# Cross-engine waits around the first-attention values, the routing transposes and the x2 stores in the software-pipelined attention phase

A Trainium2 kernel in raw Bass, reviewed for correctness before it was run.

## The reference

~~~python
import numpy as np
import jax
import jax.numpy as jnp
def _softmax(x, axis=-1):
    return jax.nn.softmax(x, axis=axis)
def _gelu(x):
    return jax.nn.gelu(x, approximate=True)
def _silu(x):
    return jax.nn.silu(x)
def _sigmoid(x):
    return jax.nn.sigmoid(x)
def _layernorm(x, axis=-1, eps=1e-05):
    m = jnp.mean(x, axis=axis, keepdims=True)
    v = jnp.var(x, axis=axis, keepdims=True)
    return (x - m) / jnp.sqrt(v + eps)
def _scatter_add(tgt, idx, src, axis=0):
    return tgt.at[idx].add(src)
def _segment_sum(src, seg, n):
    return jax.ops.segment_sum(src, seg, n)
kernel_name = 'mk_decoder_postln_d1_seqx_r8_459dbf'
def setup_inputs(seed: int=0):
    np.random.seed(seed)
    _w = jnp.asarray
    def _rec_inputs():
        import jax
        import jax.numpy as jnp
        _rk = jax.random.key(seed)
        x = -0.000125 + 0.9999 * jax.random.normal(jax.random.fold_in(_rk, 1), (128, 64, 128), jnp.float32)
        _lenS = 64 - jax.random.randint(jax.random.fold_in(_rk, 7), (128,), 0, max(1, 64 // 4) + 1, jnp.int32)
        _lenS2 = 64 - jax.random.randint(jax.random.fold_in(_rk, 8), (128,), 0, max(1, 64 // 4) + 1, jnp.int32)
        _ctx_1024P = jax.random.normal(jax.random.fold_in(_rk, 11), (128, 16, 128), jnp.float32)
        _ctx_1024c = jax.random.dirichlet(jax.random.fold_in(_rk, 511), 0.3 * jnp.ones((16,), jnp.float32), (128, 64))
        _ctx_1024t = jnp.einsum('bsk,bkd->bsd', _ctx_1024c, _ctx_1024P)
        _ctx_1024t = _ctx_1024t * jax.lax.rsqrt(jnp.mean(jnp.square(_ctx_1024t)) + 1e-12) * 0.953939
        ctx_1024 = -1.52775e-05 + 0.999936 * (_ctx_1024t + 0.3 * jax.random.normal(jax.random.fold_in(_rk, 611), (128, 64, 128), jnp.float32))
        return (x, ctx_1024)
    x, ctx_1024 = _rec_inputs()
    def _L0_attn_setup():
        import jax, jax.numpy as jnp
        import numpy as np
        import math
        D_MODEL = 128
        key = jax.random.key(seed)
        ks = jax.random.split(key, 7)
        B, S, D = (4, 512, D_MODEL)
        s = 0.02
        return {'hidden_states': jax.random.normal(ks[0], (B, S, D), jnp.float32), 'Wq': jax.random.normal(ks[1], (D, D), jnp.float32) * s, 'bq': jnp.zeros((D,), jnp.float32), 'Wk': jax.random.normal(ks[2], (D, D), jnp.float32) * s, 'bk': jnp.zeros((D,), jnp.float32), 'Wv': jax.random.normal(ks[3], (D, D), jnp.float32) * s, 'bv': jnp.zeros((D,), jnp.float32)}
    _L0_attn_all = _L0_attn_setup()
    _L0_attn_in = {k: v for k, v in _L0_attn_all.items() if k in ('Wq', 'bq', 'Wk', 'bk', 'Wv', 'bv')}
    del _L0_attn_all
    def _L0_xattn_setup():
        import jax, jax.numpy as jnp
        import numpy as np
        from math import sqrt
        key = jax.random.key(seed)
        kq, kk, kv = jax.random.split(key, 3)
        B, S, D = (8, 512, 128)
        q = jax.random.normal(kq, (B, S, D), dtype=jnp.float32)
        k = jax.random.normal(kk, (B, S, D), dtype=jnp.float32)
        v = jax.random.normal(kv, (B, S, D), dtype=jnp.float32)
        return {'q': q, 'k': k, 'v': v}
    _L0_xattn_all = _L0_xattn_setup()
    _L0_xattn_in = {k: v for k, v in _L0_xattn_all.items() if k in ()}
    del _L0_xattn_all
    def _L0_ffn_setup():
        import jax, jax.numpy as jnp
        import numpy as np
        B, S, D, F, E, NS, K = (2, 128, 128, 512, 8, 8, 2)
        FS = F // NS
        key = jax.random.key(seed)
        ks = jax.random.split(key, 8)
        scale = 0.02
        return {'hidden_states': jax.random.normal(ks[0], (B, S, D), jnp.float32), 'gate_W': jax.random.normal(ks[1], (E, D), jnp.float32) * scale, 'w1_e': jax.random.normal(ks[2], (E, D, F), jnp.float32) * scale, 'w3_e': jax.random.normal(ks[3], (E, D, F), jnp.float32) * scale, 'w2_e': jax.random.normal(ks[4], (E, F, D), jnp.float32) * scale, 'w1_s': jax.random.normal(ks[5], (NS, D, FS), jnp.float32) * scale, 'w3_s': jax.random.normal(ks[6], (NS, D, FS), jnp.float32) * scale, 'w2_s': jax.random.normal(ks[7], (NS, FS, D), jnp.float32) * scale}
    _L0_ffn_all = _L0_ffn_setup()
    _L0_ffn_in = {k: v for k, v in _L0_ffn_all.items() if k in ('gate_W', 'w1_e', 'w3_e', 'w2_e', 'w1_s', 'w3_s', 'w2_s')}
    del _L0_ffn_all
    return {'x': x, 'ctx_1024': ctx_1024, 'L0_attn_Wq': _L0_attn_in['Wq'], 'L0_attn_bq': _L0_attn_in['bq'], 'L0_attn_Wk': _L0_attn_in['Wk'], 'L0_attn_bk': _L0_attn_in['bk'], 'L0_attn_Wv': _L0_attn_in['Wv'], 'L0_attn_bv': _L0_attn_in['bv'], 'L0_ffn_gate_W': _L0_ffn_in['gate_W'], 'L0_ffn_w1_e': _L0_ffn_in['w1_e'], 'L0_ffn_w3_e': _L0_ffn_in['w3_e'], 'L0_ffn_w2_e': _L0_ffn_in['w2_e'], 'L0_ffn_w1_s': _L0_ffn_in['w1_s'], 'L0_ffn_w3_s': _L0_ffn_in['w3_s'], 'L0_ffn_w2_s': _L0_ffn_in['w2_s']}
def reference(x, ctx_1024, L0_attn_Wq, L0_attn_bq, L0_attn_Wk, L0_attn_bk, L0_attn_Wv, L0_attn_bv, L0_ffn_gate_W, L0_ffn_w1_e, L0_ffn_w3_e, L0_ffn_w2_e, L0_ffn_w1_s, L0_ffn_w3_s, L0_ffn_w2_s):
    import jax
    import jax.numpy as jnp
    def _L0_attn_ref(hidden_states, Wq, bq, Wk, bk, Wv, bv):
        import jax, jax.numpy as jnp
        import numpy as np
        import math
        D_MODEL = 128
        D = hidden_states.shape[-1]
        scale = 1.0 / math.sqrt(D)
        q = hidden_states @ Wq.T + bq
        k = hidden_states @ Wk.T + bk
        v = hidden_states @ Wv.T + bv
        q = jax.nn.softmax(q, axis=-1)
        k = jax.nn.softmax(k, axis=-2) * scale
        v = jax.nn.softmax(v, axis=-2)
        attn = jnp.einsum('bqd,bkd->bqk', q, k)
        out = jnp.einsum('bqk,bkd->bqd', attn, v)
        return out
    def _L0_xattn_ref(q, k, v):
        import jax, jax.numpy as jnp
        import numpy as np
        from math import sqrt
        S = q.shape[1]
        scale = 1.0 / sqrt(S)
        qn = q * scale
        kn = k * scale
        kv_mat = jnp.einsum('bsd,bse->bde', kn, v)
        out = jnp.einsum('bsd,bde->bse', qn, kv_mat)
        return out
    def _L0_ffn_ref(hidden_states, gate_W, w1_e, w3_e, w2_e, w1_s, w3_s, w2_s):
        import jax, jax.numpy as jnp
        import numpy as np
        B, S, D, F, E, NS, K = (2, 128, 128, 512, 8, 8, 2)
        FS = F // NS
        b, s, d = hidden_states.shape
        e = gate_W.shape[0]
        flat = hidden_states.reshape(-1, d)
        T = flat.shape[0]
        logits = (flat @ gate_W.T).astype(jnp.float32)
        probs = jax.nn.softmax(logits, axis=-1)
        top_v, top_i = jax.lax.top_k(probs, K)
        gates = jnp.zeros((T, e), probs.dtype).at[jnp.arange(T)[:, None], top_i].set(top_v)
        g = jax.nn.silu(jnp.einsum('td,edf->etf', flat, w1_e))
        u = jnp.einsum('td,edf->etf', flat, w3_e)
        out_e = jnp.einsum('etf,efd->etd', g * u, w2_e)
        routed = jnp.einsum('te,etd->td', gates, out_e).reshape(b, s, d)
        gs = jax.nn.silu(jnp.einsum('bsd,ndf->nbsf', hidden_states, w1_s))
        us = jnp.einsum('bsd,ndf->nbsf', hidden_states, w3_s)
        shared = jnp.einsum('nbsf,nfd->bsd', gs * us, w2_s) / w1_s.shape[0]
        alpha = 0.5
        return alpha * shared + (1.0 - alpha) * routed
    x = _layernorm(x + _L0_attn_ref(x, L0_attn_Wq, L0_attn_bq, L0_attn_Wk, L0_attn_bk, L0_attn_Wv, L0_attn_bv), axis=-1)
    x = _layernorm(x + _L0_xattn_ref(x, ctx_1024, ctx_1024), axis=-1)
    x = _layernorm(x + _L0_ffn_ref(x, L0_ffn_gate_W, L0_ffn_w1_e, L0_ffn_w3_e, L0_ffn_w2_e, L0_ffn_w1_s, L0_ffn_w3_s, L0_ffn_w2_s), axis=-1)
    return x
_drawn_inputs = setup_inputs
def setup_inputs(seed=0):
    import zlib
    import numpy as np
    out = dict(_drawn_inputs(seed))
    spreads = {'L0_attn_bq': (0.0, 2.0), 'L0_attn_bk': (0.0, 2.0), 'L0_attn_bv': (0.0, 2.0)}
    factors = {'L0_attn_Wq': 48.088,
     'L0_attn_Wk': 57.869,
     'L0_attn_Wv': 54.44,
     'L0_ffn_gate_W': 8.0,
     'L0_ffn_w1_e': 8.0,
     'L0_ffn_w3_e': 8.0,
     'L0_ffn_w2_e': 8.0,
     'L0_ffn_w1_s': 8.0,
     'L0_ffn_w3_s': 8.0,
     'L0_ffn_w2_s': 8.0}
    for name, (base, spread) in spreads.items():
        noise = np.random.default_rng([zlib.crc32(name.encode()), seed]).standard_normal(out[name].shape)
        drawn = base * np.exp(spread * noise) if base else spread * noise
        out[name] = jnp.asarray(drawn.astype(out[name].dtype))
    for name, factor in factors.items():
        out[name] = (out[name] * factor).astype(out[name].dtype)
    return out
~~~

## The kernel before

This version failed with a data race:

~~~text
RaceCondition: Single-core race (core 0)
READ(v1) without proper synchronization with prior op WRITE(v1) which is Activation instruction #408, but this READ is only synchronized with Activation instructions through #407.
Prior Instruction I-1325 : ACT Activation wait:S[vT_ps]>=16 out=[dt.float32@v1_set:[[512, 128], [1, 512]]] in=[dt.float32@bank0_set:[[512, 128], [1, 512]], 0, 1, 0] func=ActivationFunctionType.Copy  update:S[v_ok]++1
Current Instruction I-971 :  PE Matmult wait:S[sa_ok]>=16 out=[dt.float32@bank4_set:[[512, 128], [1, 128]]] in=[dt.float32@v1_set:[[512, 128], [1, 128]], dt.float32@sc_a_set:[[512, 128], [1, 128]]] start_tensor_calc=True stop_tensor_calc=True tile_size=(128, 128) tile_position=(0, 0) 
~~~

Parts that the change does not touch are left out, as marked.

~~~python
from contextlib import ExitStack
import concourse.bass as bass
from concourse import mybir
F32 = mybir.dt.float32
BF16 = mybir.dt.bfloat16
I32 = mybir.dt.int32
U32 = mybir.dt.uint32
ACT = mybir.ActivationFunctionType
ALU = mybir.AluOpType
AX = mybir.AxisListType
ds = bass.ds
P = 128
B, S, D = 128, 64, 128
T = B * S
GT = 4
GN = GT * P
NG = T // GN
NT = T // P
GB = GN // S
E, F, K = 8, 512, 2
FC = F // P
NS, FS = 8, 64
SHARED = E
NB = T * K // P + E
EPS = 1e-5
Q_SCALE = float(D) ** -0.5
X_SCALE = 1.0 / S
ALPHA = 0.5
assert NS * FS == F and NB % 2 == 0 and NG % 2 == 0 and NT <= 256 and 2 * P <= 256 and NB <= 256
class Done:
    def __init__(self, engine, sem, before=0):
        self.engine, self.sem, self.before, self.n = engine, sem, before, 0
    def add(self, instruction):
        self.n += 1
        return instruction.then_inc(self.sem, 1)
    def wait(self):
        self.engine.wait_ge(self.sem, self.before + self.n)
    def link(self, instruction):
        self.add(instruction)
        self.wait()
class Turns:
    def __init__(self, engine, sem, name, first):
        self.engine, self.sem, self.count = engine, sem, engine.alloc_register(name)
        engine.reg_mov(self.count, first)
    def wait(self, value):
        if isinstance(value, int):
            self.engine.wait_ge(self.sem, value)
        else:
            self.engine.wait_ge(self.sem, self.engine.snap(self.count))
            self.engine.reg_add(self.count, self.count, 1)
def over(ap, n):
    return ap.unsqueeze(2).broadcast_to([ap.shape[0], ap.shape[1], n])
def across(ap, n):
    return ap.unsqueeze(1).broadcast_to([ap.shape[0], n, ap.shape[1]])
def decoder(nc, x, ctx, wq, bq, wk, bk, wv, bv, gate_w, w1_e, w3_e, w2_e, w1_s, w3_s, w2_s, out):
    stack = ExitStack()
    with stack:
        def sb(name, shape, dt=F32):
            return stack.enter_context(nc.sbuf_tensor(name, shape, dt))
        def sem(name):
            return stack.enter_context(nc.semaphore(name))
        bank = [stack.enter_context(nc.psum_tensor(f"bank{i}", [P, 512], F32)) for i in range(8)]
        x_rows = x.rearrange("b s d -> (b s) d")
        ctx_rows = ctx.rearrange("b s d -> (b s) d")
        out_rows = out.rearrange("b s d -> (b s) d")
        x2_rows = nc.dram_tensor("x2_rows", (T, D), F32, kind="Internal").ap()
        x2T_cols = nc.dram_tensor("x2T_cols", (D, T), F32, kind="Internal").ap()
        y_rows = nc.dram_tensor("y_rows", (T * K + NB * P, D), F32, kind="Internal").ap()
        def group_rows(rows, g):
            return rows[ds(g * GN, GN), :].rearrange("(j p) d -> p j d", p=P)
        w1 = sb("w1", [P, E + 1, F])
        w3 = sb("w3", [P, E + 1, F])
        w2 = sb("w2", [P, E + 1, FC * D])
        x2_all = sb("x2_all", [P, NT, D])
        ident = sb("ident", [P, P])
        top_v = sb("top_v", [P, NT, 8])
        top_i = sb("top_i", [P, NT, K])
        gates = sb("gates", [P, K, NT])
        src_tab = sb("src_tab", [P, NB], U32)
        dst_tab = sb("dst_tab", [P, NB], U32)
        w_at = sb("w_at", [P, NB], I32)
        minus_half = sb("minus_half", [P, 2 * GT])
        weights_in = sem("weights_in")
        attention(nc, sem, bank, locals())
        routing(nc, sem, bank, locals())
        experts(nc, sem, bank, locals())
        combine(nc, sem, bank, locals())
def attention(nc, sem, bank, m):
    bk, bv, bq, gate_w = m["bk"], m["bv"], m["bq"], m["gate_w"]
    group_rows, x_rows, ctx_rows = m["group_rows"], m["x_rows"], m["ctx_rows"]
    x2_rows, x2T_cols = m["x2_rows"], m["x2T_cols"]
    w1, w3, w2, ident = m["w1"], m["w3"], m["w2"], m["ident"]
    x2_all, top_v, top_i = m["x2_all"], m["top_v"], m["top_i"]
    minus_half, weights_in = m["minus_half"], m["weights_in"]
    stack = ExitStack()
    with stack:
        def sb(name, shape, dt=F32):
            return stack.enter_context(nc.sbuf_tensor(name, shape, dt))
        def pair(name, shape, dt=F32):
            return [sb(f"{name}{n}", shape, dt) for n in range(2)]
        def sems(names):
            return [sem(n) for n in names.split()]
        w_raw = sb("w_raw", [P, 3, D])
        gw_raw = sb("gw_raw", [E, D])
        wT = sb("wT", [P, 3, D])
        gwT = sb("gwT", [P, E])
        bq_row = sb("bq_row", [1, GT, D])
        ones_row = sb("ones_row", [1, P])
        bkv = sb("bkv", [P, 2])
        mask_a = sb("mask_a", [P, P])
        mask_x = sb("mask_x", [P, P])
        x_in = pair("x_in", [P, GT, D])
        x_res = pair("x_res", [P, GT, D])
        c_in = pair("c_in", [P, GT, D])
        xT = sb("xT", [P, GN])
        cT = sb("cT", [P, GN])
        x1T = sb("x1T", [P, GN])
        x2T = pair("x2T", [P, GN])
        eq = sb("eq", [P, GT, D])
        ek = pair("ek", [P, GB, S])
        ev = sb("ev", [P, GB, S])
        qT = pair("qT", [P, GN])
        vn = sb("vn", [P, GB, S])
        v = pair("v", [P, GT, D])
        sc_a = sb("sc_a", [P, GT, P])
        sc_x = sb("sc_x", [P, GT, P])
        y1 = sb("y1", [P, GT, D])
        y2 = sb("y2", [P, GT, D])
        x1 = pair("x1_", [P, GT, D])
        x2 = pair("x2_", [P, GT, D])
        nmax = sb("nmax", [P, GT])
        kvmax = sb("kvmax", [P, 2, GB])
        kvneg = sb("kvneg", [P, 2, GB])
        kvbias = sb("kvbias", [P, 2, GB])
        sums = sb("sums", [P, GT + 2 * GB])
        rsum = pair("rsum", [P, GT + 2 * GB])
        st = pair("st", [P, GT, 6])
        mv = pair("mv", [P, GT, 2])
        ve = pair("ve", [P, GT])
        rs = pair("rs", [P, GT])
        vs = sb("vs", [P, GT, 8])
        ix = sb("ix", [P, GT, 8], U32)
        small_in, consts, wT_ps, wT_ok = sems("small_in consts wT_ps wT_ok")
        x_ld, r_ld, c_ld, stored = (sems(f"{n}0 {n}1") for n in ("x_ld", "r_ld", "c_ld", "stored"))
        xT_ps, xT_ok, q_ps, k_ps, v_ps, qmax_ok, kvmax_ok, kvneg_ok, kvbias_ok = sems(
            "xT_ps xT_ok q_ps k_ps v_ps qmax_ok kvmax_ok kvneg_ok kvbias_ok")
        eq_ok, ek_ok, ev_ok, rqk_ok, rv_ok, vn_ok, qT_ps, qT_ok, vT_ps, v_ok = sems(
            "eq_ok ek_ok ev_ok rqk_ok rv_ok vn_ok qT_ps qT_ok vT_ps v_ok")
        sa_ps, sa_ok, o1_ps, cT_ps, cT_ok, x1T_ps, x1T_ok, sx_ps, sx_ok, o2_ps = sems(
            "sa_ps sa_ok o1_ps cT_ps cT_ok x1T_ps x1T_ok sx_ps sx_ok o2_ps")
        y_ok, st_ok, mv_ok, ve_ok, rs_ok, xn_ok = (
            sems(f"{n}1 {n}2") for n in ("y_ok", "st_ok", "mv_ok", "ve_ok", "rs_ok", "xn_ok"))
        x2T_ps, x2T_ok, l_ps, vs_ok, ix_ok, top_ok = sems("x2T_ps x2T_ok l_ps vs_ok ix_ok top_ok")
        def tiles(b):
            return bank[b][:, :].rearrange("p (j n) -> p j n", j=GT)
        def batches(b):
            return bank[b][:, :].rearrange("p (j n) -> p j n", j=GB)
        def later(g, n):
            return not isinstance(g, int) or g >= n
        def steps(engine, step, first, stages):
            def at_of(j, par, known):
                def at(s):
                    if known is not None and not 0 <= known - s < NG:
                        return None
                    return (j * 2 + par - s, j + (par - s) // 2, (par - s) % 2)
                return at
            for i in range(first):
                step(at_of(i // 2, i % 2, i))
            with engine.Fori(first // 2, NG // 2) as j:
                for par in range(2):
                    step(at_of(j, par, None))
            for i in range(NG, NG + stages - 1):
                step(at_of(i // 2, i % 2, i))
        FIRST, STAGES = 6, 5
        PROJECT, SOFTEN, MIX, CROSS, ROUTE = range(STAGES)
        block = stack.enter_context(nc.Block())
        @block.sync
        def _(sp):
            for n, w in enumerate((m["wq"], m["wk"], m["wv"])):
                sp.dma_start(w_raw[:, n, :], w).then_inc(small_in, 16)
            sp.dma_start(gw_raw[:, :], gate_w).then_inc(small_in, 16)
            for j in range(GT):
                sp.dma_start(bq_row[:, j, :], bq.rearrange("(a n) -> a n", a=1)).then_inc(small_in, 16)
            sp.dma_start(bkv[:, 0:1], bk.rearrange("(n a) -> n a", a=1)).then_inc(small_in, 16)
            sp.dma_start(bkv[:, 1:2], bv.rearrange("(n a) -> n a", a=1)).then_inc(small_in, 16)
            def step(at):
                if now := at(0):
                    g, gj, gp = now
                    if later(g, 2):
                        sp.wait_ge(xT_ps, g - 1)
                    sp.dma_start(x_in[gp][:, :, :], group_rows(x_rows, g)).then_inc(x_ld[gp], 16)
                if now := at(6):
                    g, gj, gp = now
                    sp.wait_ge(xn_ok[1], g + 1)
                    sp.dma_start(group_rows(x2_rows, g), x2[gp][:, :, :]).then_inc(stored[gp], 16)
                    sp.dma_start(x2_all[:, ds(g * GT, GT), :], x2[gp][:, :, :]).then_inc(stored[gp], 16)
                    sp.wait_ge(x2T_ok, g + 1)
                    sp.dma_start(x2T_cols[:, ds(g * GN, GN)], x2T[gp][:, :]).then_inc(stored[gp], 16)
                if now := at(2):
                    g, gj, gp = now
                    if later(g, 2):
                        sp.wait_ge(y_ok[0], g - 1)
                    sp.dma_start(x_res[gp][:, :, :], group_rows(x_rows, g)).then_inc(r_ld[gp], 16)
                if now := at(3):
                    g, gj, gp = now
                    if later(g, 2):
                        sp.wait_ge(o2_ps, g - 1)
                    sp.dma_start(c_in[gp][:, :, :], group_rows(ctx_rows, g)).then_inc(c_ld[gp], 16)
            steps(sp, step, FIRST, 7)
            for par in range(2):
                sp.wait_ge(stored[par], 48 * (NG // 2))
        @block.gpsimd
        def _(pool):
            c = Done(pool, consts)
            c.add(nc.gpsimd.memset(ident[:, :], 0.0))
            c.add(nc.gpsimd.memset(ones_row[:, :], 1.0))
            c.add(nc.gpsimd.memset(minus_half[:, :], -0.5))
            for mask, value in ((mask_a, Q_SCALE), (mask_x, X_SCALE)):
                c.add(nc.gpsimd.memset(mask[:, :], 0.0))
                c.wait()
                c.link(nc.gpsimd.memset(mask[0:S, 0:S], value))
                c.link(nc.gpsimd.memset(mask[S:P, S:P], value))
            c.wait()
            c.add(nc.gpsimd.affine_select(out=ident[:, :], in_=ident[:, :], compare_op=ALU.not_equal, fill=1.0,
                                          base=0, pattern=[[-1, P]], channel_multiplier=1))
            assert c.n == N_CONSTS
            rs_turn = [Turns(pool, rs_ok[n], f"n_rs{n}", 5 - n) for n in range(2)]
            def normalise(n, g, y, to):
                pool.wait_ge(ve_ok[n], g + 1)
                nc.gpsimd.tensor_tensor(rs[n][:, :], ve[n][:, :], minus_half[:, 0:GT], ALU.pow).then_inc(rs_ok[n], 1)
                rs_turn[n].wait(g + 1)
                for t in range(GT):
                    last = nc.gpsimd.tensor_scalar(to[:, t, :], y[:, t, :], mv[n][:, t, 0:1], rs[n][:, t:t + 1],
                                                   ALU.subtract, ALU.mult)
                last.then_inc(xn_ok[n], 1)
            def step(at):
                if now := at(MIX):
                    g, gj, gp = now
                    if later(g, 2):
                        pool.wait_ge(y_ok[1], g - 1)
                    normalise(0, g, y1, x1[gp])
                if now := at(CROSS):
                    g, gj, gp = now
                    if later(g, 2):
                        pool.wait_ge(stored[gp], 48 * gj)
                    normalise(1, g, y2, x2[gp])
                if now := at(SOFTEN):
                    g, gj, gp = now
                    pool.wait_ge(rv_ok, g + 1)
                    nc.gpsimd.tensor_tensor(vn[:, :, :], ev[:, :, :], over(rsum[gp][:, GT + GB:], S),
                                            ALU.mult).then_inc(vn_ok, 1)
            steps(pool, step, FIRST, STAGES)
        @block.tensor
        def _(pe):
            pe.wait_ge(small_in, 16 * 10)
            pe.wait_ge(consts, N_CONSTS)
            for n in range(3):
                nc.tensor.transpose(bank[0][:, n * D:(n + 1) * D], w_raw[:, n, :], ident[:, :])
            nc.tensor.transpose(bank[0][:, 3 * D:3 * D + E], gw_raw[:, :], ident[0:E, 0:E]).then_inc(wT_ps, 1)
            pe.wait_ge(wT_ok, 1)
            def transposes(b, of):
                for t in range(GT):
                    last = nc.tensor.transpose(bank[b][:, t * P:(t + 1) * P], of(t), ident[:, :])
                return last
            def products(b, lhsT, rhs):
                for t in range(GT):
                    last = nc.tensor.matmul(bank[b][:, t * P:(t + 1) * P], lhsT(t), rhs(t), start=True, stop=True)
                return last
            def two(ap, t):
                return ap[:, 2 * t:2 * t + 2, :].rearrange("p a s -> p (a s)")
            def step(at):
                project, soften, mix, cross, route = (at(s) for s in range(STAGES))
                if project:
                    g, gj, gp = project
                    pe.wait_ge(x_ld[gp], 16 * (gj + 1))
                    if later(g, 2):
                        pe.wait_ge(v_ok, g - 1)
                    transposes(0, lambda t: x_in[gp][:, t, :]).then_inc(xT_ps, 1)
                if mix:
                    g, gj, gp = mix
                    pe.wait_ge(qT_ok, g + 1)
                    if later(g, 1):
                        pe.wait_ge(y_ok[0], g)
                    products(4, lambda t: two(ek[gp], t), lambda t: qT[gp][:, t * P:(t + 1) * P]).then_inc(sa_ps, 1)
                if cross:
                    g, gj, gp = cross
                    pe.wait_ge(c_ld[gp], 16 * (gj + 1))
                    if later(g, 1):
                        pe.wait_ge(sx_ok, g)
                    transposes(5, lambda t: c_in[gp][:, t, :]).then_inc(cT_ps, 1)
                    pe.wait_ge(xn_ok[0], g + 1)
                    if later(g, 1):
                        pe.wait_ge(y_ok[1], g)
                    transposes(6, lambda t: x1[gp][:, t, :]).then_inc(x1T_ps, 1)
                if soften:
                    g, gj, gp = soften
                    pe.wait_ge(eq_ok, g + 1)
                    if later(g, 0):
                        if project:
                            pe.wait_ge(xT_ok, g + 2)
                        else:
                            pe.wait_ge(v_ok, g)
                    transposes(0, lambda t: eq[:, t, :]).then_inc(qT_ps, 1)
                if project:
                    g, gj, gp = project
                    pe.wait_ge(xT_ok, g + 1)
                    nc.tensor.matmul(bank[1][:, :], ones_row[:, :], bq_row[:, :, :].rearrange("a j d -> a (j d)"),
                                     start=True, stop=False)
                    for t in range(GT):
                        last = nc.tensor.matmul(bank[1][:, t * P:(t + 1) * P], xT[:, t * P:(t + 1) * P],
                                                wT[:, 0, :], start=False, stop=(t == GT - 1))
                    last.then_inc(q_ps, 1)
                if mix:
                    g, gj, gp = mix
                    pe.wait_ge(sa_ok, g + 1)
                    products(4, lambda t: sc_a[:, t, :], lambda t: v[gp][:, t, :]).then_inc(o1_ps, 1)
                if cross:
                    g, gj, gp = cross
                    pe.wait_ge(cT_ok, g + 1)
                    pe.wait_ge(x1T_ok, g + 1)
                    products(5, lambda t: cT[:, t * P:(t + 1) * P],
                             lambda t: x1T[:, t * P:(t + 1) * P]).then_inc(sx_ps, 1)
                if route:
                    g, gj, gp = route
                    if later(g, 1):
                        pe.wait_ge(ix_ok, g)
                    transposes(7, lambda t: x2[gp][:, t, :]).then_inc(x2T_ps, 1)
                if project:
                    g, gj, gp = project
                    if later(g, 1):
                        pe.wait_ge(ek_ok, g)
                    nc.tensor.matmul(bank[2][:, :], wT[:, 1, :], xT[:, :], start=True, stop=True).then_inc(k_ps, 1)
                if cross:
                    g, gj, gp = cross
                    pe.wait_ge(sx_ok, g + 1)
                    products(6, lambda t: sc_x[:, t, :], lambda t: c_in[gp][:, t, :]).then_inc(o2_ps, 1)
                if route:
                    g, gj, gp = route
                    pe.wait_ge(x2T_ok, g + 1)
                    for t in range(GT):
                        last = nc.tensor.matmul(bank[7][:, t * E:(t + 1) * E], x2T[gp][:, t * P:(t + 1) * P],
                                                gwT[:, :], start=True, stop=True)
                    last.then_inc(l_ps, 1)
                if project:
                    g, gj, gp = project
                    if later(g, 1):
                        pe.wait_ge(ev_ok, g)
                    nc.tensor.matmul(bank[3][:, :], wT[:, 2, :], xT[:, :], start=True, stop=True).then_inc(v_ps, 1)
                if soften:
                    g, gj, gp = soften
                    pe.wait_ge(vn_ok, g + 1)
                    pe.wait_ge(qT_ok, g + 1)
                    transposes(0, lambda t: two(vn, t)).then_inc(vT_ps, 1)
            steps(pe, step, FIRST, STAGES)
        @block.scalar
        def _(act):
            act.wait_ge(x_ld[1], 16)
            act.dma_start(w1[:, 0:E, :], m["w1_e"].rearrange("e d f -> d e f")).then_inc(weights_in, 16)
            act.dma_start(w3[:, 0:E, :], m["w3_e"].rearrange("e d f -> d e f")).then_inc(weights_in, 16)
            act.dma_start(w1[:, SHARED, :].rearrange("d (n f) -> d n f", n=NS),
                          m["w1_s"].rearrange("n d f -> d n f")).then_inc(weights_in, 16)
            act.dma_start(w3[:, SHARED, :].rearrange("d (n f) -> d n f", n=NS),
                          m["w3_s"].rearrange("n d f -> d n f")).then_inc(weights_in, 16)
            for e in range(E):
                act.dma_start(w2[:, e, :].rearrange("p (c d) -> p c d", c=FC),
                              m["w2_e"][e].rearrange("(c p) d -> p c d", p=P)).then_inc(weights_in, 16)
            act.dma_start(w2[:, SHARED, :].rearrange("p (c d) -> p c d", c=FC),
                          m["w2_s"].rearrange("n f d -> (n f) d").rearrange("(c p) d -> p c d", p=P)
                          ).then_inc(weights_in, 16)
            act.wait_ge(wT_ps, 1)
            nc.scalar.activation(wT[:, :, :].rearrange("p a d -> p (a d)"), bank[0][:, 0:3 * D], ACT.Copy)
            nc.scalar.activation(gwT[:, :], bank[0][:, 3 * D:3 * D + E], ACT.Copy).then_inc(wT_ok, 1)
            def exps(n, e, gp):
                for b in range(GB):
                    col = GT + n * GB + b
                    last = nc.scalar.activation(e[:, b, :], batches(2 + n)[:, b, :], ACT.Exp,
                                                bias=kvbias[:, n, b:b + 1], accum_out=sums[:, col:col + 1])
                return last
            def step(at):
                project, soften, mix, cross, route = (at(s) for s in range(STAGES))
                if project:
                    g, gj, gp = project
                    act.wait_ge(xT_ps, g + 1)
                    nc.scalar.activation(xT[:, :], bank[0][:, :], ACT.Copy).then_inc(xT_ok, 1)
                if soften:
                    g, gj, gp = soften
                    act.wait_ge(qmax_ok, g + 1)
                    for t in range(GT):
                        last = nc.scalar.activation(eq[:, t, :], tiles(1)[:, t, :], ACT.Exp, bias=nmax[:, t:t + 1],
                                                    accum_out=sums[:, t:t + 1])
                    last.then_inc(eq_ok, 1)
                if cross:
                    g, gj, gp = cross
                    act.wait_ge(cT_ps, g + 1)
                    nc.scalar.activation(cT[:, :], bank[5][:, :], ACT.Copy).then_inc(cT_ok, 1)
                    act.wait_ge(x1T_ps, g + 1)
                    nc.scalar.activation(x1T[:, :], bank[6][:, :], ACT.Copy).then_inc(x1T_ok, 1)
                if soften:
                    g, gj, gp = soften
                    act.wait_ge(kvbias_ok, g + 1)
                    exps(0, ek[gp], gp).then_inc(ek_ok, 1)
                if route:
                    g, gj, gp = route
                    act.wait_ge(x2T_ps, g + 1)
                    if later(g, 2):
                        act.wait_ge(stored[gp], 48 * gj)
                    nc.scalar.activation(x2T[gp][:, :], bank[7][:, :], ACT.Copy).then_inc(x2T_ok, 1)
                if soften:
                    g, gj, gp = soften
                    exps(1, ev, gp).then_inc(ev_ok, 1)
                    act.wait_ge(vT_ps, g + 1)
                    nc.scalar.activation(v[gp][:, :, :].rearrange("p t d -> p (t d)"), bank[0][:, :],
                                         ACT.Copy).then_inc(v_ok, 1)
            steps(act, step, FIRST, STAGES)
            act.wait_ge(weights_in, 16 * (5 + E))
        @block.vector
        def _(dve):
            st_turn = [Turns(dve, st_ok[n], f"n_st{n}", 5 - n) for n in range(2)]
            l_turn = Turns(dve, l_ps, "n_l", 3)
            vs_turn = Turns(dve, vs_ok, "n_vs", 3)
            def stats(n, g, y):
                dve.wait_ge(y_ok[n], g + 1)
                for t in range(GT):
                    last = nc.vector.bn_stats(st[n][:, t, :], y[:, t, :])
                last.then_inc(st_ok[n], 1)
                st_turn[n].wait(g + 1)
                for t in range(GT):
                    last = nc.vector.bn_aggr(mv[n][:, t, :], st[n][:, t, :])
                last.then_inc(mv_ok[n], 1)
                dve.wait_ge(mv_ok[n], g + 1)
                nc.vector.tensor_scalar(ve[n][:, :], mv[n][:, :, 1], EPS, None, ALU.add).then_inc(ve_ok[n], 1)
            def step(at):
                project, soften, mix, cross, route = (at(s) for s in range(STAGES))
                if mix:
                    g, gj, gp = mix
                    dve.wait_ge(sa_ps, g + 1)
                    nc.vector.tensor_tensor(sc_a[:, :, :], tiles(4), across(mask_a[:, :], GT),
                                            ALU.mult).then_inc(sa_ok, 1)
                if soften:
                    g, gj, gp = soften
                    dve.wait_ge(ek_ok, g + 1)
                    nc.vector.reciprocal(rsum[gp][:, 0:GT + GB], sums[:, 0:GT + GB]).then_inc(rqk_ok, 1)
                if mix:
                    g, gj, gp = mix
                    dve.wait_ge(o1_ps, g + 1)
                    dve.wait_ge(r_ld[gp], 16 * (gj + 1))
                    if later(g, 1):
                        dve.wait_ge(xn_ok[0], g)
                    for t in range(GT):
                        last = nc.vector.scalar_tensor_tensor(y1[:, t, :], tiles(4)[:, t, :], rsum[gp][:, t:t + 1],
                                                              x_res[gp][:, t, :], ALU.mult, ALU.add)
                    last.then_inc(y_ok[0], 1)
                if cross:
                    g, gj, gp = cross
                    dve.wait_ge(sx_ps, g + 1)
                    nc.vector.tensor_tensor(sc_x[:, :, :], tiles(5), across(mask_x[:, :], GT),
                                            ALU.mult).then_inc(sx_ok, 1)
                if mix:
                    g, gj, gp = mix
                    stats(0, g, y1)
                if project:
                    g, gj, gp = project
                    dve.wait_ge(q_ps, g + 1)
                    nc.vector.reduce_max(nmax[:, :], tiles(1), AX.X, negate=True).then_inc(qmax_ok, 1)
                if soften:
                    g, gj, gp = soften
                    dve.wait_ge(rqk_ok, g + 1)
                    dve.wait_ge(qT_ps, g + 1)
                    nc.vector.tensor_tensor(qT[gp][:, :].rearrange("p (b s) -> p b s", b=GB), batches(0),
                                            over(rsum[gp][:, GT:GT + GB], S), ALU.mult).then_inc(qT_ok, 1)
                if cross:
                    g, gj, gp = cross
                    dve.wait_ge(o2_ps, g + 1)
                    if later(g, 1):
                        dve.wait_ge(xn_ok[1], g)
                    nc.vector.tensor_tensor(y2[:, :, :], tiles(6), x1[gp][:, :, :], ALU.add).then_inc(y_ok[1], 1)
                    stats(1, g, y2)
                if project:
                    g, gj, gp = project
                    dve.wait_ge(k_ps, g + 1)
                    nc.vector.reduce_max(kvmax[:, 0, :], batches(2), AX.X)
                if soften:
                    g, gj, gp = soften
                    dve.wait_ge(ev_ok, g + 1)
                    nc.vector.reciprocal(rsum[gp][:, GT + GB:], sums[:, GT + GB:]).then_inc(rv_ok, 1)
                if project:
                    g, gj, gp = project
                    dve.wait_ge(v_ps, g + 1)
                    nc.vector.reduce_max(kvmax[:, 1, :], batches(3), AX.X).then_inc(kvmax_ok, 1)
                if route:
                    g, gj, gp = route
                    l_turn.wait(g + 1)
                    for t in range(GT):
                        last = nc.vector.max(vs[:, t, :], bank[7][:, t * E:(t + 1) * E])
                    last.then_inc(vs_ok, 1)
                if project:
                    g, gj, gp = project
                    dve.wait_ge(kvmax_ok, g + 1)
                    for n in range(2):
                        last = nc.vector.tensor_scalar(kvneg[:, n, :], kvmax[:, n, :], bkv[:, n:n + 1], -1.0,
                                                       ALU.add, ALU.mult)
                    last.then_inc(kvneg_ok, 1)
                if route:
                    g, gj, gp = route
                    vs_turn.wait(g + 1)
                    for t in range(GT):
                        last = nc.vector.max_index(ix[:, t, :], vs[:, t, :], bank[7][:, t * E:(t + 1) * E])
                    last.then_inc(ix_ok, 1)
                if project:
                    g, gj, gp = project
                    dve.wait_ge(kvneg_ok, g + 1)
                    for n in range(2):
                        last = nc.vector.tensor_scalar(kvbias[:, n, :], kvneg[:, n, :], bkv[:, n:n + 1], None, ALU.add)
                    last.then_inc(kvbias_ok, 1)
                if route:
                    g, gj, gp = route
                    dve.wait_ge(ix_ok, g + 1)
                    nc.vector.tensor_copy(top_v[:, ds(g * GT, GT), :], vs[:, :, :])
                    nc.vector.tensor_copy(top_i[:, ds(g * GT, GT), :], ix[:, :, 0:K]).then_inc(top_ok, 1)
            steps(dve, step, FIRST, STAGES)
N_CONSTS = 10
def routing(nc, sem, bank, m):
    w1, w3, w2, x2_all, x2T_cols = m["w1"], m["w3"], m["w2"], m["x2_all"], m["x2T_cols"]
    top_v, top_i, gates = m["top_v"], m["top_i"], m["gates"]
    src_tab, dst_tab, w_at = m["src_tab"], m["dst_tab"], m["w_at"]
    stack = ExitStack()
    with stack:
        def sb(name, shape, dt=F32):
            return stack.enter_context(nc.sbuf_tensor(name, shape, dt))
        NK = NT * K
        OH = GT * K
# ... lines 532 to 593 left out
        @block.sync
        def _(sp):
            def step(g, j, par, first):
                if not first:
                    sp.wait_ge(u_ps, (g - 1) * FC)
                sp.dma_start(x2T[par][:, :], x2T_cols[:, ds(g * GN, GN)]).then_inc(x_ld[par], 16)
            groups(sp, step)
        @block.gpsimd
        def _(pool):
# ... lines 603 to 760 left out
R_CONSTS = 11
R_SELF = 2 + 6 + E + 1 + 2 * K + 1 + 4
def experts(nc, sem, bank, m):
# ... lines 764 to 767 left out
    with stack:
        def sb(name, shape, dt=F32):
            return stack.enter_context(nc.sbuf_tensor(name, shape, dt))
# ... lines 771 to 910 left out
def combine(nc, sem, bank, m):
# ... lines 912 to 914 left out
    with stack:
        def sb(name, shape, dt=F32):
            return stack.enter_context(nc.sbuf_tensor(name, shape, dt))
# ... lines 918 to 935 left out
        @block.sync
        def _(sp):
            def load(g, par):
                sp.dma_start(yk[par][:, :, :, :].rearrange("p t k d -> p t (k d)"),
                             both[ds(g * GN, GN), :].rearrange("(t p) d -> p t d", p=P)).then_inc(y_ld[par], 16)
            for g in range(2):
                load(g, g)
            with sp.Fori(1, NG // 2) as j:
                for par in range(2):
                    g = j * 2 + par
                    sp.wait_ge(z_ok, g - 1)
                    load(g, par)
        @block.gpsimd
# ... lines 949 to 1012 left out
N_SUMS = 2 * GT
_INS = ["x", "ctx_1024", "L0_attn_Wq", "L0_attn_bq", "L0_attn_Wk", "L0_attn_bk", "L0_attn_Wv", "L0_attn_bv",
        "L0_ffn_gate_W", "L0_ffn_w1_e", "L0_ffn_w3_e", "L0_ffn_w2_e", "L0_ffn_w1_s", "L0_ffn_w3_s", "L0_ffn_w2_s"]
def kernel(**inputs):
# ... lines 1017 to 1022 left out
    for name in _INS:
        a = _np.ascontiguousarray(inputs[name])
        arrays[f"in_{name}_dram"] = a
        args.append(nc.dram_tensor(f"in_{name}_dram", a.shape, _mybir.dt.from_np(a.dtype), kind="ExternalInput").ap())
    out = nc.dram_tensor("out_0_dram", (B, S, D), _mybir.dt.float32, kind="ExternalOutput").ap()
# ... lines 1028 to 1031 left out
~~~

## The change

The attention phase runs five pipeline stages over 16 groups of 512 rows, with unrolled head and tail steps around a dynamic loop. The change makes the second matmul of self-attention wait for its own `v` tile, and makes the routing transposes wait for the second layer norm and for the previous group's top-k copies. All three stores of a group now go out after that group's transposed copy exists, so one semaphore count covers the whole group. The waits are meant to hold by themselves in every step, including the tail steps where the earlier stages are absent.

~~~diff
--- before.py
+++ after.py
@@ -190,12 +190,11 @@
                         sp.wait_ge(xT_ps, g - 1)
                     sp.dma_start(x_in[gp][:, :, :], group_rows(x_rows, g)).then_inc(x_ld[gp], 16)
                 if now := at(6):
                     g, gj, gp = now
-                    sp.wait_ge(xn_ok[1], g + 1)
+                    sp.wait_ge(x2T_ok, g + 1)
                     sp.dma_start(group_rows(x2_rows, g), x2[gp][:, :, :]).then_inc(stored[gp], 16)
                     sp.dma_start(x2_all[:, ds(g * GT, GT), :], x2[gp][:, :, :]).then_inc(stored[gp], 16)
-                    sp.wait_ge(x2T_ok, g + 1)
                     sp.dma_start(x2T_cols[:, ds(g * GN, GN)], x2T[gp][:, :]).then_inc(stored[gp], 16)
                 if now := at(2):
                     g, gj, gp = now
                     if later(g, 2):
@@ -311,8 +310,9 @@
                                                 wT[:, 0, :], start=False, stop=(t == GT - 1))
                     last.then_inc(q_ps, 1)
                 if mix:
                     g, gj, gp = mix
+                    pe.wait_ge(v_ok, g + 1)
                     pe.wait_ge(sa_ok, g + 1)
                     products(4, lambda t: sc_a[:, t, :], lambda t: v[gp][:, t, :]).then_inc(o1_ps, 1)
                 if cross:
                     g, gj, gp = cross
@@ -321,10 +321,11 @@
                     products(5, lambda t: cT[:, t * P:(t + 1) * P],
                              lambda t: x1T[:, t * P:(t + 1) * P]).then_inc(sx_ps, 1)
                 if route:
                     g, gj, gp = route
+                    pe.wait_ge(xn_ok[1], g + 1)
                     if later(g, 1):
-                        pe.wait_ge(ix_ok, g)
+                        pe.wait_ge(top_ok, g)
                     transposes(7, lambda t: x2[gp][:, t, :]).then_inc(x2T_ps, 1)
                 if project:
                     g, gj, gp = project
                     if later(g, 1):
~~~

## The check

The check is the build for the chip, then a run in the instruction-level simulator with its race detector on. The run must end, and the outputs must be finite and agree with the reference within bounds. The ways it can end:

A. it passes
B. a data race: two accesses to the same memory (SBUF, PSUM or DRAM) that nothing orders, a PSUM bank conflict among them
C. a semaphore race: a wait that different increments can meet, or an increment or clear that is not ordered with a wait and can change what the wait sees
D. deadlock or hang: instructions wait on each other for ever, whether the build finds the cycle, the simulator stops, or the run times out
E. NaN or inf turns up in an output or on the way
F. wrong values: finite, but they differ from the reference by more than the check allows
G. a read of memory that was never written or still holds another tile's data, or an access out of bounds
H. the build refuses the kernel: no space, an operand or instruction that the hardware rules do not allow, or a check of the builder such as low-precision accumulation
I. the chip stops the program with an error

## The review, before the run

Sizes: `NG` = 16. Steps 0–5 are unrolled, 6–15 form the loop, and 16–19 are the tail (16–21 on the sync queue). In the tail, project stops after step 15, soften after 16, mix after 17 and cross after 18. An ordering borrowed from an absent stage is the main risk.

**`v`.** ACT writes `v[gp]` for group g in step g+1, and PE reads it in step g+2.
- In steps 2–15, project's `pe.wait_ge(v_ok, g - 1)` already gives count i-1, which is what mix needs.
- Step 16 gets 15 from the soften else branch.
- Step 17 had nothing for group 15, which is the reported race. `pe.wait_ge(v_ok, g + 1)` now asks for 16.
- ACT produces that in step 16 from `vT_ps`, which PE signals before step 17, so there is no cycle.

**`x2` into PE.** In steady state `vn_ok` of the previous step covered GpSimd's CROSS. From step 18 it does not. `pe.wait_ge(xn_ok[1], g + 1)` closes this.
- GpSimd CROSS for group i-4 needs `stored` of group i-6, issued in sync step i.
- Ahead of those stores, that sync step needs only `x2T_ok` ≥ i-5, from ACT step i-2, and `xT_ps` ≥ i-1, from PE step i-2. The chain descends.

**Bank 7, `vs`, `ix`.** `pe.wait_ge(top_ok, g)` follows both `max_index` and the copies of group g-1. Through `l_ps` it also orders DVE's next write of `vs` and `ix` after its own copies. DVE reaches `top_ok` of step i-1 using only PE work of step i-1.

**`stored`.** Each group adds 48.
- GpSimd and ACT wait for `48 * gj`, exactly the sum over earlier groups of that parity.
- The Trainium skill's page "DMA: Bandwidth & Descriptors" warns that transfers sharing a semaphore can fill each other's counts.
- Group g's stores now all follow `x2T_ok` ≥ g+1, which follows both waits for group g. No later increment can meet them.
- SP's read of `x2` is ordered by `x2T_ok`, `x2T_ps`, then `xn_ok[1]`.

**Other buffers, with the tail counted.**
- Bank 0: `xT_ok` g+2, or `v_ok` g in step 16, precedes the `eq` transposes. `qT_ok` precedes `vT`. Safe.
- Banks 1–3: `eq_ok`, `ek_ok` and `ev_ok` precede the next writes. Safe.
- Bank 4: `y_ok[0]` ≥ g, then `sa_ok`. Safe.
- Banks 5 and 6: `sx_ok` and `y_ok[1]` ≥ g, then `cT_ok` and `x1T_ok`. Safe.
- `ek[1]` in step 16: `qmax_ok` 16 implies `q_ps` 16, which PE issues after the group 13 product. Safe.
- `rsum[gp]`: DVE has waited for `rqk_ok` before y1, and `y_ok[0]` in `stats` precedes the next write. Safe.
- `x1[gp]`: `y_ok[1]` ≥ g-1 implies `o2_ps`, covering PE and DVE readers. Safe.
- `y1`, `y2`, `mv`, `ve`, `rs`: DVE waits for `xn_ok[n]` ≥ g before rewriting the first four and before the `ve_ok[n]` that GpSimd waits for ahead of rewriting `rs`. Safe.
- `x2T[gp]`: `stored` covers the DMA and the newer `x2T_ps` covers PE. Safe.
- `sc_a`, `sc_x`, `cT`, `x1T`: the next PE signal follows the earlier PE reads. Safe.
- `x_in`, `x_res`, `c_in`: reloads wait for `xT_ps`, `y_ok[0]` and `o2_ps` at g-1. Safe.

**Counts.** `small_in` has 3+1+4+2 = 10 transfers, `consts` 3+6+1 = 10, and `weights_in` 4+8+1 = 13. The `Turns` start values 5, 4 and 3 match groups 4, 3 and 2 at step 6.

**Build and numerics.** The new wait values use offsets already present on the same engine, and no buffer or shape changes. The score layout [key, query], block masks, deferred denominators and max subtraction agree with the reference. The exponents stay bounded.

**Least trust.** The earlier run stopped at the tail of attention, so routing, experts and combine were not exercised by it, and most of their code is not shown. The hand-over to them rests on the `nc.Block()` exit: sync waits for `stored` and ACT for `weights_in`, but nothing waits explicitly for the last `top_ok`. The visible reloads, `u_ps` at `(g - 1) * FC` and `z_ok` at `g - 1`, look right.

Chances: A 0.71, B 0.14, C 0.03, D 0.04, E 0.01, F 0.04, G 0.01, H 0.01, I 0.01.

Forecast: A

## The result

The version passed the check.

## Why

**`v` in the self-attention product.** The failed run above decides this one. The matmul carries `wait:S[sa_ok]>=16`. `pe.wait_ge(sa_ok, g + 1)` makes that group 15, which mix handles in step 17.

- ACT writes `v1` for group 15 as its last instruction of step 16.
- Up to step 15, project's `pe.wait_ge(v_ok, g - 1)` gives mix the count it needs. In step 16 the soften else branch gives `v_ok` ≥ 15, enough for group 14. In step 17 both stages are absent.
- PE's step-16 wait on `vn_ok` reaches back only to the `ev` exponentials. The `v` copy follows them on ACT, which fits the tool's "only synchronized with Activation instructions through #407".
- The new `pe.wait_ge(v_ok, g + 1)` asks for 16 directly. A wait for `g` would ask for 15 and leave the race. No cycle arises, because ACT needs only `vT_ps` = 16, which PE signals at the end of step 16.

**`x2` into the routing transposes.** GpSimd runs MIX, CROSS, SOFTEN in each step, so PE's wait on `vn_ok` in one step covers that step's CROSS, whose group PE routes in the next. This works through step 17.

- In step 18 PE routes group 14. GpSimd wrote that tile in step 17, where SOFTEN is absent. `xn_ok[0]` ≥ 16 comes from MIX, ahead of CROSS.
- `pe.wait_ge(xn_ok[1], g + 1)` orders steps 18 and 19. Leaving it out should have given a second race; this was not run.

**The count in `stored`.** Both GpSimd (`x2`) and ACT (`x2T`) wait for `48 * gj`.

- In the old order, two stores of group g could go out after `xn_ok[1]` ≥ g+1, before ACT had passed its own wait for `48 * gj`. GpSimd waits for the same count ahead of that `xn_ok[1]`, so group g-2's three stores had landed by then and no count was missing. Those increments were still not ordered with ACT's wait, but they came after all the increments that it counts, so they could not change what the wait sees.
- Now all three stores follow `sp.wait_ge(x2T_ok, g + 1)`. ACT signals it after its own wait, and it depends, through PE, on GpSimd's CROSS. No increment of group g can meet either wait. The failed run used the old order, and its report names only the `v1` race.
- The later stores cause no deadlock. CROSS for group g runs in step g+3 and needs the stores of group g-2, which need ACT's work of step g+2.

**`vs` and `ix`.** `ix_ok` is signalled before the copies into `top_v` and `top_i`. `pe.wait_ge(top_ok, g)` follows them, and `l_ps` carries that order back to DVE's next `max`. The failed run used the old wait and its report names only the `v1` race, so the need for this change is not shown.

**Not settled.** The failed run lacks all the changes at once and its report names only the race on `v`, so the need for the others rests on reading. Much of routing, experts and combine is omitted from the listing. Their correctness, and the hand-over of the last `top_v` and `top_i` copies, rest on the pass alone.

## On a chip

No run on a chip is shown, so timing and numerical margin there remain open. The Trainium skill's page "ScalarE: Activation LUTs" reports `exp` measured up to 165 ULP from exact, and this kernel's softmaxes use that function.

## The review in hindsight

The review was right, and two steps decided it. It counted the tail separately from the steady state: "In the tail, project stops after step 15, soften after 16, mix after 17 and cross after 18." That turned the reported race into a question to put to every buffer. It showed that step 17 had no wait for group 15's `v`, and that the `x2` transposes lose their indirect order from step 18.

The second was following each new wait back to its producer, for example "The chain descends", which closed the deadlock suspicion with step numbers.

On `stored` it proved the new order safe. It did not spell out how the old order differed: two early stores of group g were not ordered with ACT's wait on the same semaphore, although GpSimd's wait had already seen that count reached. The verdict did not need it.

Its largest remaining doubt, the later phases, came from code left out above and could not be closed by reading.

## What to carry to other kernels

In a software pipeline with unrolled head and tail, check every cross-engine read once for each set of active stages. The failed run above lost its order exactly where the stages that had supplied the wait no longer ran, and a direct wait on the producer's count closed it. When several DMAs add to one semaphore, check that no later group's transfer can start until either every wait on the earlier total has been met or the earlier transfers have landed; the Trainium skill's page "DMA: Bandwidth & Descriptors" describes transfers in flight filling each other's counts.
